# A change to a kernel

A Trainium2 kernel in raw Bass. Each change is traced through the code before it is run; then its result is given, and at the end why.

## The inputs

From the reference program:

~~~python
kernel_name = 'mk_xattn_ffn_d1_seqx_r4_c5d6ed'
~~~

The reference program's inputs, by name, type and shape:

~~~text
x: float32 [4, 512, 256]
ctx_1024: float32 [4, 512, 256]
L0_xattn_wq: float32 [256, 256]
L0_xattn_bq: float32 [256]
L0_xattn_wk: float32 [256, 256]
L0_xattn_bk: float32 [256]
L0_xattn_wv: float32 [256, 256]
L0_xattn_bv: float32 [256]
L0_xattn_wo: float32 [256, 256]
L0_xattn_bo: float32 [256]
L0_ffn_positions: int32 [256]
L0_ffn_theta: float32 [32]
L0_ffn_gamma1: float32 [256]
L0_ffn_gamma2: float32 [256]
L0_ffn_q_w: float32 [256, 1024]
L0_ffn_q_b: float32 [1024]
L0_ffn_k_w: float32 [256, 1024]
L0_ffn_k_b: float32 [1024]
L0_ffn_v_w: float32 [256, 1024]
L0_ffn_v_b: float32 [1024]
L0_ffn_o_w: float32 [1024, 256]
L0_ffn_o_b: float32 [256]
L0_ffn_router_w: float32 [256, 31]
L0_ffn_router_b: float32 [31]
L0_ffn_sh_w1: float32 [256, 256]
L0_ffn_sh_b1: float32 [256]
L0_ffn_sh_w2: float32 [256, 256]
L0_ffn_sh_b2: float32 [256]
L0_ffn_re_w1: float32 [31, 256, 256]
L0_ffn_re_b1: float32 [31, 256]
L0_ffn_re_w2: float32 [31, 256, 256]
L0_ffn_re_b2: float32 [31, 256]
~~~

## The kernel

This version passes the check below. Parts that the changes do not touch are left out, as marked.

~~~python
from contextlib import ExitStack
import numpy as np
import concourse.bass as bass
from concourse import mybir
from concourse.alu_op_type import AluOpType as ALU
F32 = mybir.dt.float32
F32R = mybir.dt.float32r
BF16 = mybir.dt.bfloat16
I32 = mybir.dt.int32
U32 = mybir.dt.uint32
ACT = mybir.ActivationFunctionType
AX = mybir.AxisListType
P = 128
B, S, D = 4, 512, 256
TOK = B * S
TILES = TOK // P
SB = S // P
DC = D // P
H = 16
D1 = D // H
D2 = 64
W2 = H * D2
QUADS = B * H // 4
E = 31
TOPK = 3
FF = 256
# ... lines 27 to 37 left out
KCOL = [0, 512, 1024, 896]
KLEN = [S - P * kb for kb in range(SB)]
PCOLS = sum(KLEN)
# ... lines 41 to 48 left out
    def sb(self, name, shape, dt=F32):
        return self.stack.enter_context(self.nc.sbuf_tensor(f"{self.tag}_{name}", shape, dt))
    def ps(self, name, cols=512):
        return self.stack.enter_context(self.nc.psum_tensor(f"{self.tag}_{name}", [P, cols], F32))
    def sem(self, name):
        self.sems.append(self.nc.alloc_semaphore(f"{self.tag}_{name}"))
        return self.sems[-1]
def interleaved(x):
    return x.rearrange("t d n -> d t n")
def make_identities(nc, c):
    a = Alloc(nc, "const")
    c.ident = c.sb("ident", [P, P])
    c.ident_r = c.sb("ident_r", [P, P], F32R)
    c.mask_qk = c.sb("mask_qk", [P, S])
    with a.stack:
        filled, shaped, turned = a.sem("filled"), a.sem("shaped"), a.sem("turned")
        block = a.stack.enter_context(nc.Block())
        @block.gpsimd
        def _(pool):
            pool.memset(c.ident[:, :], 0.0).then_inc(filled, 1)
            pool.memset(c.mask_qk[:, :], 0.0).then_inc(filled, 1)
# ... lines 70 to 75 left out
        def _(dve):
            dve.wait_ge(shaped, 1)
            dve.tensor_scalar(c.ident_r[:, :], c.ident[:, :], -1.0, None, ALU.mult).then_inc(turned, 1)
            dve.wait_ge(turned, 1)
            dve.wait_ge(shaped, 2)
def project1(nc, c, t):
    a = Alloc(nc, "p1")
    with a.stack:
# ... lines 84 to 94 left out
        qb = [a.ps(f"qb{i}") for i in range(2)]
# ... lines 96 to 105 left out
        counted, turned, theta_in, reduced, sine = (a.sem(n) for n in ("counted", "turned", "theta_in", "reduced", "sine"))
        theta, angle, whole, turn = a.sb("theta", [P, 1]), a.sb("angle", [P, S]), a.sb("whole", [P, S]), a.sb("turn", [P, 2, S])
# ... lines 108 to 121 left out
        def _(sp):
# ... lines 123 to 131 left out
            for u in range(4 * B):
# ... lines 133 to 135 left out
                for n, src in enumerate((high, low, high) if is_q else (high, high, low)):
                    sp.dma_start(dst[n], src[:, u % 4, :].bitcast(F32)).then_inc(stack_out[u % 4], 16)
# ... lines 138 to 146 left out
        def _(act):
# ... lines 148 to 151 left out
            act.dma_start(bv[:, :], t["L0_xattn_bv"].to_broadcast([P, D])).then_inc(w_in, 16)
            act.wait_ge(w_in, 16 * 6)
            act.activation(bq4[:, :], bq[:, :], ACT.Copy, scale=SCALE).then_inc(bq_scaled, 1)
            def turned_ctx(b):
                for k in range(DC):
                    n = DC * b + k
                    act.wait_ge(c_turned, n + 1)
                    act.activation(cT[:, k, S * b:S * b + S], tb[n % 2][:, :], ACT.Copy).then_inc(c_copied, 1)
            def unit(u):
# ... lines 161 to 166 left out
                act.activation(full[:, u % 4, :], qb[u % 2][:, :], ACT.Identity,
                               bias=(bq4 if is_q else bk)[:, m:m + 1], scale=SCALE if is_q else 1.0).then_inc(qk_full, 1)
# ... lines 169 to 181 left out
            for n, table in enumerate((c.sin, c.cos)):
                act.wait_ge(reduced, n + 1)
                act.activation(table[:, :], turn[:, n, :], ACT.Sin).then_inc(sine, 1)
            act.wait_ge(sine, 2)
            for table, scaled in ((c.sin, c.sin_q), (c.cos, c.cos_q)):
                act.activation(scaled[:, :], table[:, :], ACT.Copy, scale=D2 ** -0.5)
        @block.tensor
        def _(pe):
            def turn(src, banks, b, copied, turned):
                for k in range(DC):
                    n = DC * b + k
                    if n >= 2:
                        pe.wait_ge(copied, n - 1)
                    for s in range(SB):
                        mm = pe.transpose(banks[n % 2][:, P * s:P * s + P], src[:, SB * b + s, P * k:P * k + P],
                                          c.ident[:, :])
                    mm.then_inc(turned, 1)
            def unit(u, w, src):
# ... lines 200 to 202 left out
                for k in range(DC):
                    mm = pe.matmul(qb[u % 2][:, :], w[:, k, P * m:P * m + P], src[:, k, S * b:S * b + S],
# ... lines 205 to 216 left out
            turn(ctx_in, tb[0:2], 0, c_copied, c_turned)
            for b in range(B):
# ... lines 219 to 225 left out
                if b + 1 < B:
                    pe.wait_ge(c_in[b + 1], 16)
                    turn(ctx_in, tb[0:2], b + 1, c_copied, c_turned)
                pe.wait_ge(xl_ready, SB * (b + 1))
                turn(xl, tb[2:4], b, x_copied, x_turned)
# ... lines 231 to 234 left out
        def _(dve):
            def angles():
                dve.wait_ge(counted, 1)
                dve.tensor_copy(angle[:, :], count[:, :]).then_inc(turned, 1)
                dve.wait_ge(theta_in, 64)
                dve.wait_ge(turned, 1)
                dve.tensor_scalar(angle[:, :], angle[:, :], theta[:, 0:1], None, ALU.mult).then_inc(turned, 1)
                dve.wait_ge(turned, 2)
                n = 2
                for i, quarter in enumerate((0.0, 0.25)):
                    tr = turn[:, i, :]
                    steps = [lambda: dve.tensor_scalar(whole[:, :], angle[:, :], 1.0 / TWO_PI, quarter, ALU.mult, ALU.add),
                             lambda: dve.tensor_scalar(whole[:, :], whole[:, :], ROUNDER, None, ALU.add),
                             lambda: dve.tensor_scalar(whole[:, :], whole[:, :], -ROUNDER, None, ALU.add),
                             lambda: dve.scalar_tensor_tensor(out=tr, in0=whole[:, :], scalar=-TWO_PI_1, in1=angle[:, :],
                                                              op0=ALU.mult, op1=ALU.add),
                             lambda: dve.scalar_tensor_tensor(out=tr, in0=whole[:, :], scalar=-TWO_PI_2, in1=tr,
                                                              op0=ALU.mult, op1=ALU.add),
                             lambda: dve.scalar_tensor_tensor(out=tr, in0=whole[:, :], scalar=-TWO_PI_3, in1=tr,
                                                              op0=ALU.mult, op1=ALU.add),
                             lambda: dve.tensor_scalar(tr, tr, TWO_PI * quarter, PI_BELOW, ALU.add, ALU.min)]
                    for s in steps:
                        s().then_inc(turned, 1)
                        n += 1
                        dve.wait_ge(turned, n)
                    dve.tensor_scalar(tr, tr, -PI_BELOW, None, ALU.max).then_inc(reduced, 1)
            def norm(b):
# ... lines 262 to 266 left out
                tiles = slice(SB * b, SB * b + SB)
# ... lines 268 to 270 left out
                dve.reciprocal(rstd[:, 2, tiles], rstd[:, 1, tiles]).then_inc(norm_step, 1)
                dve.wait_ge(norm_step, 2 * b + 2)
                for i in range(SB * b, SB * b + SB):
                    dve.tensor_scalar(xl[:, i, :], x[:, i, :], mv[:, i, 0:1], rstd[:, 2, i:i + 1],
                                      ALU.subtract, ALU.mult).then_inc(xl_ready, 1)
# ... lines 276 to 305 left out
def attention1(nc, c, t):
    a = Alloc(nc, "a1")
    HEADS = B * H
    PASSES = HEADS // 8
# ... lines 310 to 312 left out
    with a.stack:
        qm, km, zero = c.qm1, c.km1, c.zero
        vals = a.sb("vals", [P, 2, SB, 4, 32])
        probs = a.sb("probs", [P, 8, PCOLS])
# ... lines 317 to 319 left out
        sc = [a.ps(f"sc{i}") for i in range(3)]
# ... lines 321 to 326 left out
        scored, reduced, turned, row_set, st_done, exp_done, masked = (a.sem(n) for n in (
            "scored", "reduced", "turned", "row_set", "st_done", "exp_done", "masked"))
        pv_done, o_copied, first_in, inverted = (a.sem(n) for n in ("pv_done", "o_copied", "first_in", "inverted"))
        block = a.stack.enter_context(nc.Block())
        def ge(eng, sem, it, per_pass, const):
            if not isinstance(it, int):
                assert PEELED * per_pass + const > 0
                eng.wait_ge(sem, per_pass * it + const)
            elif per_pass * it + const > 0:
                eng.wait_ge(sem, per_pass * it + const)
# ... lines 337 to 344 left out
        def there(it, r):
            return not isinstance(it, int) or 0 <= 8 * it + r < HEADS
        @block.sync
        def _(sp):
            def load_stacks(it, j):
                for r in range(4 * j, 4 * j + 4):
                    ge(sp, st_done, it, 24, 3 * (r - 8) + 3)
                    head = slice(D1 * r, D1 * r + D1)
                    sp.dma_start(qm[0:SP1, r, :].bitcast(F32), interleaved(t["qs1"][it][:, head, :])).then_inc(loaded[r], 16)
                    sp.dma_start(km[0:SP1, r, :].bitcast(F32), interleaved(t["ks1"][it][:, head, :])).then_inc(loaded[r], 16)
                    sp.dma_start(qm[KR:KR + 1, r, :].bitcast(F32), zero[:, :]).then_inc(loaded[r], 16)
            def load_values(it, j):
                ge(sp, pv_done, it, 8, 4 * j - 4)
                src = t["vs1"][2 * it + j].rearrange("(kb p) d -> p kb d", p=P)
                sp.dma_start(vals[:, j % 2, :, :, :].rearrange("p kb h d -> p kb (h d)"), src).then_inc(v_loaded[j % 2], 16)
            def store_quad(it, j):
                ge(sp, o_copied, it, 2, j + 1)
                sp.dma_start(t["o1"][2 * it + j].rearrange("h d n -> (h d) n"), osb[:, j % 2, :]).then_inc(stored[j % 2], 16)
            def next_stage():
                for sl in range(2):
                    sp.wait_ge(stored[sl], 16 * SB // 2)
                for m in range(DC):
                    heads = t["o1"][2 * m:2 * m + 2].rearrange("q h d n -> (q h) d n")
                    sp.dma_start(c.rT[:, 0, m, :], heads[:, D1:D1 + 1, :].to_broadcast([8, D1, S])).then_inc(first_in, 16)
                    sp.dma_start(c.oT[:, 0, m, :], heads[:, 0:D1, :]).then_inc(first_in, 16)
                sp.dma_start(c.wo[:, :, :], t["L0_xattn_wo"].rearrange("(k p) n -> p k n", p=P)).then_inc(c.small_in, 16)
                sp.dma_start(c.bo[:, :], t["L0_xattn_bo"].to_broadcast([P, D])).then_inc(c.small_in, 16)
                sp.dma_start(c.g1[:, :], t["L0_ffn_gamma1"].to_broadcast([P, D])).then_inc(c.small_in, 16)
# ... lines 373 to 383 left out
            inputs_stored(PEELED * 8 // H)
# ... lines 385 to 403 left out
        def _(pool):
            def select(cols):
                pool.nop(nofuse=True)
                return pool.affine_select(out=cols, in_=cols, compare_op=ALU.is_ge, fill=0.0, base=0,
                                          pattern=[[0, cols.shape[1]], [1, P]], channel_multiplier=-1)
            def step(it, r):
                if there(it, r - 2):
                    h = r - 2
                    for n, (lo, hi) in enumerate(((0, P), (S, S + P), (KCOL[3], KCOL[2] + P))):
                        ge(pool, exp_done, it, 24, 3 * h + n + 1)
                        select(probs[:, h % 8, lo:hi].rearrange("p (b n) -> p b n", n=P)).then_inc(masked, 1)
            steps(pool, step, HEADS + 1)
            for m in range(DC):
                pool.wait_ge(inverted, m + 1)
                pool.tensor_tensor(c.oT[:, 0, m, :], c.oT[:, 0, m, :], c.rT[:, 0, m, :], ALU.mult).then_inc(c.o_scaled, 1)
        @block.tensor
        def _(pe):
            def score(out, sl, qb, n):
                return pe.matmul(out, qm[:, sl, P * qb:P * qb + P], km[:, sl, 0:n], start=True, stop=True)
            def shifted(sl, kb):
                return pe.matmul(st[:, KCOL[kb]:KCOL[kb] + KLEN[kb]], km[:, sl, P * kb:P * kb + P], qm[:, sl, P * kb:S],
                                 start=True, stop=True)
            def values(n, kb):
                for hq in range(4):
                    mm = pe.matmul(ob[32 * hq:32 * hq + 32, P * kb:S], vals[:, n % 2, kb, hq, :],
                                   probs[:, (4 * n + hq) % 8, KCOL[kb]:KCOL[kb] + KLEN[kb]],
                                   start=(kb == 0), stop=(kb == 3), tile_position=(0, 32 * hq))
                return mm
            def step(it, r):
                new, old, mid, late = there(it, r), there(it, r - 2), there(it, r - 1), there(it, r - 6)
                h, sl, osl = r - 2, r % 8, (r - 2) % 8
                if new:
                    pe.wait_ge(loaded[r], 16 * NLOAD * (it + 1))
                    ge(pe, reduced, it, 24, 3 * r - 2)
                    score(sc[0][:, :], sl, 3, S).then_inc(scored, 1)
                    ge(pe, reduced, it, 24, 3 * r - 1)
                    score(sc[2][:, 0:2 * P], sl, 1, 2 * P).then_inc(scored, 1)
                if old:
                    ge(pe, row_set, it, 8, r - 1)
                    ge(pe, exp_done, it, 24, 3 * (h - 1) + 1)
                    shifted(osl, 0).then_inc(st_done, 1)
                    ge(pe, exp_done, it, 24, 3 * (h - 1) + 2)
                    shifted(osl, 1)
                if late:
# ... lines 448 to 451 left out
                    if j == 0:
                        ge(pe, o_copied, it, 2, n)
                if old:
                    shifted(osl, 3).then_inc(st_done, 1)
                if late:
                    values(n, j).then_inc(pv_done, 1)
                if mid:
                    ge(pe, reduced, it, 24, 3 * (r - 1) + 3)
                    ge(pe, row_set, it, 8, r - 1)
                    for qb in range(SB):
                        mm = pe.matmul(mrow[0:1, P * qb:P * qb + P], mxr[:, (r - 1) % 2, qb:qb + 1], c.ident_r[:, :],
                                       start=True, stop=True)
                    mm.then_inc(turned, 1)
                if new:
                    ge(pe, reduced, it, 24, 3 * r)
                    score(sc[1][:, 0:3 * P], sl, 2, 3 * P)
                    score(sc[1][:, 3 * P:S], sl, 0, P).then_inc(scored, 1)
                if old:
                    ge(pe, exp_done, it, 24, 3 * h)
                    shifted(osl, 2).then_inc(st_done, 1)
            pe.wait_ge(c.rows1, 4)
            steps(pe, step, HEADS + 5)
        @block.scalar
        def _(act):
            def step(it, r):
                def exps(u):
                    h = r - 2
                    ge(act, st_done, it, 24, 3 * h + u + 1)
                    lo, hi = S * u, min(S * u + S, PCOLS)
                    act.activation(probs[:, h % 8, lo:hi], st[:, lo:hi], ACT.Exp).then_inc(exp_done, 1)
                if there(it, r - 2):
                    ge(act, pv_done, it, 8, 4 * ((r - 10) // 4) + 4)
                    exps(0)
                    exps(1)
                if there(it, r - 1):
                    h = r - 1
                    ge(act, turned, it, 8, h + 1)
                    act.activation(qm[KR:KR + 1, h % 8, :], mrow[0:1, :], ACT.Copy).then_inc(row_set, 1)
# ... lines 490 to 495 left out
                if p % 4 == 3 and there(it, p):
                    n = p // 4
                    ge(act, pv_done, it, 8, p + 1)
                    ge(act, stored[n % 2], it, 16, 16 * (n // 2))
                    act.activation(osb[:, n % 2, :], ob[:, :], ACT.Copy).then_inc(o_copied, 1)
            steps(act, step, HEADS + 5)
        @block.vector
        def _(dve):
            def largest(it, r, src, qb):
                n = P * qb + P
                dve.nop(nofuse=True)
                return dve.tensor_tensor_reduce(
                    out=junk[:, JUNK[qb]:JUNK[qb] + n], in0=src, in1=c.mask_qk[:, S - n:S], scale=1.0, scalar=-3e38,
                    op0=ALU.add, op1=ALU.max, accum_out=mxr[:, r % 2, qb:qb + 1])
            def step(it, r):
                if there(it, r):
                    ge(dve, turned, it, 8, r - 1)
                    ge(dve, scored, it, 24, 3 * r + 1)
                    largest(it, r, sc[0][:, :], 3).then_inc(reduced, 1)
                    ge(dve, scored, it, 24, 3 * r + 2)
                    largest(it, r, sc[2][:, 0:2 * P], 1).then_inc(reduced, 1)
                    ge(dve, scored, it, 24, 3 * r + 3)
                    largest(it, r, sc[1][:, 0:3 * P], 2)
                    largest(it, r, sc[1][:, 3 * P:S], 0).then_inc(reduced, 1)
            steps(dve, step, HEADS - 1)
            dve.wait_ge(first_in, 32 * DC)
            for m in range(DC):
                dve.reciprocal(c.rT[:, 0, m, :], c.rT[:, 0, m, :]).then_inc(inverted, 1)
def attention2(nc, c, t):
# ... lines 525 to 547 stand in the diff
        def ge(eng, sem, n):
            if n > 0:
                eng.wait_ge(sem, n)
        def rows(qb):
            return slice(JUNK[qb], JUNK[qb] + P * qb + P)
        @block.sync
        def _(sp):
            def load_head(h):
                ge(sp, scored, 3 * (h - SLOTS) + 3)
                cols = slice(32 * (h % 4), 32 * (h % 4) + 32)
                quad_q, quad_k = t["qs2"][h // 4], t["ks2"][h // 4]
                sl = h % SLOTS
                for dst, src in ((ka[0:D2, sl, :], quad_k[0]), (km[0:D2, sl, :], quad_k[1]),
                                 (qa[0:D2, sl, :], quad_q[0]), (qa[D2:P, sl, :], quad_q[1])):
                    sp.dma_start(dst.bitcast(F32), interleaved(src[:, cols, :])).then_inc(loaded[sl], 16)
            def load_values(n):
                ge(sp, pv_done, 2 * (n - VR) + 2)
                sp.dma_start(vals[:, n % VR, :, :, :].rearrange("p kb h d -> p kb (h d)"),
                             t["vs2"][n].rearrange("(kb p) d -> p kb d", p=P)).then_inc(v_loaded[n % VR], 16)
            def inputs_stored(batches):
                for i in range(4):
# ... lines 569 to 576 stand in the diff
                load_head(2 * p)
# ... lines 578 to 604 stand in the diff
                sl, n = h % SLOTS, P * qb + P
                pe.matmul(out[:, 0:n], qa[:, sl, P * qb:n], ka[:, sl, 0:n], start=True, stop=False)
# ... lines 607 to 613 stand in the diff
                for kb in kbs:
# ... lines 615 to 621 stand in the diff
            for r in range(HEADS + TURN + 2):
                u, p, half = r - TURN, (r - TURN - 2) // 2, r % 2
                if head(r):
                    pe.wait_ge(loaded[r % SLOTS], 64 * (r // SLOTS + 1))
                    pe.wait_ge(doubled, r + 1)
# ... lines 627 to 642 stand in the diff
                    score(sc[1][:, 3 * P:S], r, 0).then_inc(scored, 1)
                if 0 <= p < PAIRS:
# ... lines 645 to 658 stand in the diff
                u, h, p = r - TURN - 1, r - 1, (r - TURN - 4) // 2
# ... lines 660 to 672 stand in the diff
        @block.vector
        def _(dve):
# ... lines 675 to 700 stand in the diff
                if head(r):
# ... lines 702 to 709 stand in the diff
    def add(self, instruction, by=1):
        self.n += by
        instruction.then_inc(self.sem, by)
        return self.n
def inverse_root(dve, r, cols, tick, rooted, n):
    v, root, inv, out = (r[:, i, cols] for i in range(4))
    dve.wait_ge(rooted, n)
    k = tick.add(dve.reciprocal(inv, root))
    dve.wait_ge(tick.sem, k)
    k = tick.add(dve.tensor_mul(out, inv, inv))
    dve.wait_ge(tick.sem, k)
    k = tick.add(dve.tensor_mul(out, out, v))
    dve.wait_ge(tick.sem, k)
    k = tick.add(dve.tensor_scalar(out, out, -0.5, 1.5, ALU.mult, ALU.add))
    dve.wait_ge(tick.sem, k)
    k = tick.add(dve.tensor_mul(out, out, inv))
    dve.wait_ge(tick.sem, k)
def project2(nc, c, t):
    a = Alloc(nc, "p2")
    with a.stack:
        oT, rT, x, wo, bo, g1, bqk, bv = c.oT, c.rT, c.x, c.wo, c.bo, c.g1, c.bqk, c.bv
        srec = a.sb("srec", [(B - 1) * H, S])
        x1, xn = a.sb("x1", [P, 2, SB, D]), a.sb("xn", [P, 2, SB, D])
        sq = a.sb("sq", [P, D])
        stats, mv = a.sb("stats", [P, TILES, 6]), a.sb("mv", [P, TILES, 2])
        r1, r2 = a.sb("r1", [P, 4, TILES]), a.sb("r2", [P, 4, TILES])
# ... lines 736 to 773 left out
        def _(sp):
            sp.dma_start(srec[:, :], t["o1"][SB:, :, D1, :].rearrange("q h n -> (q h) n")).then_inc(s_in, 16)
            def load(b):
# ... lines 777 to 780 left out
                for m in range(DC):
# ... lines 782 to 788 left out
                    sp.dma_start(rT[:, b % 2, m, :], heads.to_broadcast([8, D1, S])).then_inc(o_in[b], 16)
            def store(b):
                sp.wait_ge(xn_done, SB * (b + 1))
                for src, name in ((x1, "x1"), (xn, "xn")):
                    sp.dma_start(t[name][SB * b:SB * b + SB].rearrange("s p d -> p s d"), src[:, b % 2, :, :])\
# ... lines 794 to 823 left out
        def _(act):
            def high_weight(i):
                act.activation(wh[i][:, :, :], c.wqkv[:, i, :, :], ACT.Copy).then_inc(split_h, 1)
            def aside(b, n):
                cols = slice(SB * b, SB * b + SB)
                if n == 3:
                    act.wait_ge(root_asked, 2 * b + 1)
                    act.activation(r1[:, 1, cols], r1[:, 0, cols], ACT.Sqrt).then_inc(rooted, 1)
                if n == 4:
# ... lines 833 to 835 left out
                    for i in range(SB):
                        m = SB * b + i
                        act.activation(xn[:, b % 2, i, :], x1[:, b % 2, i, :], ACT.Identity, bias=shift[:, m:m + 1],
                                       scale=r1[:, 3, m:m + 1]).then_inc(xf_done, 1)
                    for i in range(SB):
# ... lines 841 to 844 left out
                        act.activation(sq[:, :], xn[:, b % 2, i, :], ACT.Square, accum_out=ssum[:, m:m + 1]).then_inc(squared, 1)
                if n == 5:
                    act.wait_ge(root_asked, 2 * b + 2)
                    act.activation(r2[:, 1, cols], r2[:, 0, cols], ACT.Sqrt).then_inc(rooted, 1)
            def parts(b):
                for k in range(DC):
                    act.wait_ge(t_done, DC * b + k + 1)
                    act.activation(xh[:, k, b % 2, :], op[k][:, :], ACT.Copy).then_inc(h_copied, 1)
            def value_half(n):
# ... lines 854 to 857 left out
                act.activation(vout[:, i % 2, S * half:S * half + S], vb[half][:, :], ACT.Copy).then_inc(v_full, 1)
            def rotated_high(u):
                if u >= ROT:
                    act.wait_ge(u_out[u % ROT], 64 * (u // ROT))
                for half in range(2):
                    act.wait_ge(rotated, 2 * u + half + 1)
                    act.activation(roth[:, u % ROT, half, :], rot[:, u % ROT, half, :], ACT.Copy).then_inc(rot_high, 1)
# ... lines 865 to 881 left out
        def _(pe):
# ... lines 883 to 894 left out
            def turn(b):
                pe.wait_ge(xn_done, SB * (b + 1))
                for k in range(DC):
                    for i in range(SB):
                        mm = pe.transpose(op[k][:, P * i:P * i + P], xn[:, b % 2, i, P * k:P * k + P], c.ident[:, :])
                    mm.then_inc(t_done, 1)
            def unit(u):
# ... lines 902 to 906 left out
                for half in range(2):
                    cols = slice(2 * P * g + P * half, 2 * P * g + P * half + P)
                    bank = ub[2 * (u % 2) + half]
                    n = 0
                    for k in range(DC):
                        for wt, xt in ((wh[i], xh), (wh[i], xlo), (wl[i], xh)):
                            mm = pe.matmul(bank[:, :], wt[:, k, cols], xt[:, k, b % 2, :], start=(n == 0), stop=(n == 5))
                            n += 1
                mm.then_inc(unit_done, 1)
            def value_half(n):
                i, half = n // 2, n % 2
                b, cols = i // SB, slice(S * half, S * half + S)
                toks = slice(P * (i % SB), P * (i % SB) + P)
# ... lines 920 to 924 left out
                pe.matmul(vb[half][:, :], ones[:, :], bvp[:, cols], start=True, stop=False)
                for k in range(DC):
                    for xt, wt in ((xh, wh[2]), (xh, wl[2]), (xlo, wh[2])):
                        mm = pe.matmul(vb[half][:, :], xt[:, k, b % 2, toks], wt[:, k, cols], start=False,
# ... lines 929 to 931 left out
            turn(0)
            for b in range(B):
                pe.wait_ge(parts_done, DC * (b + 1))
                for n in range(UNITS):
                    unit(UNITS * b + n)
                    if n == UNITS - 1 and b + 1 < B:
                        turn(b + 1)
# ... lines 939 to 942 left out
        def _(pool):
            def aside(b, n):
                if n == 0:
                    pool.wait_ge(o_in[b], 16 * 2 * DC)
                    for m in range(DC):
                        pool.tensor_tensor(oT[:, b % 2, m, :], oT[:, b % 2, m, :], rT[:, b % 2, m, :], ALU.mult).then_inc(c.o_scaled, 1)
# ... lines 949 to 981 left out
        def _(dve):
            tick = Tally(tick_s)
            def aside(b, n):
                cols = slice(SB * b, SB * b + SB)
# ... lines 986 to 1000 left out
                if n == 3:
                    dve.tensor_scalar(r1[:, 0, cols], mv[:, cols, 1], EPS, None, ALU.add).then_inc(root_asked, 1)
                if n == 4:
                    dve.wait_ge(root_asked, 2 * b + 1)
                    inverse_root(dve, r1, cols, tick, rooted, 2 * b + 1)
                    dve.scalar_tensor_tensor(out=shift[:, cols], in0=mv[:, cols, 0], scalar=-1.0, in1=r1[:, 3, cols],
                                             op0=ALU.mult, op1=ALU.mult).then_inc(shifted, 1)
                if n == 5:
                    dve.wait_ge(squared, SB * (b + 1))
                    dve.tensor_scalar(r2[:, 0, cols], ssum[:, cols], 1.0 / D, EPS, ALU.mult, ALU.add).then_inc(root_asked, 1)
                if n == 6:
                    dve.wait_ge(root_asked, 2 * b + 2)
                    inverse_root(dve, r2, cols, tick, rooted, 2 * b + 2)
                    for i in range(SB):
                        m = SB * b + i
                        dve.scalar_tensor_tensor(out=xn[:, b % 2, i, :], in0=xn[:, b % 2, i, :], scalar=r2[:, 3, m:m + 1],
                                                 in1=g1[:, :], op0=ALU.mult, op1=ALU.mult).then_inc(xn_done, 1)
# ... lines 1018 to 1021 left out
            def unit(u):
# ... lines 1023 to 1025 left out
                for n, (half, table) in enumerate(((0, cos), (1, sin), (0, sin), (1, cos))):
                    if u >= 2:
                        dve.wait_ge(rotated, 2 * (u - 2) + n // 2 + 1)
                    dve.scalar_tensor_tensor(out=prod[:, u % 2, n, :], in0=ub[2 * (u % 2) + half][:, :],
                                             scalar=bqk[:, is_k, 2 * g + half:2 * g + half + 1], in1=table[:, :],
                                             op0=ALU.add, op1=ALU.mult).then_inc(prods, 1)
# ... lines 1032 to 1039 left out
            dve.reciprocal(srec[:, :], srec[:, :]).then_inc(srec_done, 1)
# ... lines 1041 to 1055 left out
def mix(nc, c, t):
    a = Alloc(nc, "mx")
    with a.stack:
        CH = W2 // P
        oT, ow = c.o2, c.ow
        ob, g2, sb2 = (a.sb(n, [P, D]) for n in ("ob", "g2", "sb2"))
        rb, sb1 = a.sb("rb", [P, E]), a.sb("sb1", [P, FF // P])
# ... lines 1063 to 1065 left out
        ssum, r2 = a.sb("ssum", [P, TILES]), a.sb("r2", [P, 4, TILES])
        anT = a.sb("anT", [P, DC, S])
        hid = a.sb("hid", [P, FF // P, S])
        op, tp, hp, yp = ([a.ps(f"{n}{i}") for i in range(2)] for n in ("op", "tp", "hp", "yp"))
# ... lines 1070 to 1079 left out
        TURN = CH - 3
# ... lines 1081 to 1106 left out
        def _(act):
# ... lines 1108 to 1110 left out
            for dst, name in ((ob, "L0_ffn_o_b"), (g2, "L0_ffn_gamma2"), (sb2, "L0_ffn_sh_b2"), (rb, "L0_ffn_router_b")):
                act.dma_start(dst[:, :], t[name].to_broadcast([P, dst.shape[1]])).then_inc(small_in, 16)
# ... lines 1113 to 1116 left out
            def pre(b):
                for i in range(SB):
# ... lines 1119 to 1123 left out
                    act.activation(an[:, b % 2, i, :], ao[:, b % 2, i, :], ACT.Square, accum_out=ssum[:, n:n + 1]).then_inc(squared, 1)
                act.wait_ge(root_asked, b + 1)
                cols = slice(SB * b, SB * b + SB)
                act.activation(r2[:, 1, cols], r2[:, 0, cols], ACT.Sqrt).then_inc(rooted, 1)
            def post(b):
                for k in range(DC):
# ... lines 1130 to 1132 left out
                    act.activation(anT[:, k, :], tp[k][:, :], ACT.Copy).then_inc(t_copied, 1)
# ... lines 1134 to 1145 left out
        def _(pe):
            def turn(b):
                pe.wait_ge(an_done, SB * (b + 1))
                if b:
                    pe.wait_ge(l_done, b)
                else:
                    pe.wait_ge(small_in, 16 * NSMALL)
                for k in range(DC):
                    for i in range(SB):
                        mm = pe.transpose(tp[k][:, P * i:P * i + P], an[:, b % 2, i, P * k:P * k + P], c.ident[:, :])
                    mm.then_inc(t_done, 1)
# ... lines 1157 to 1213 left out
        def _(dve):
# ... lines 1215 to 1222 left out
            def norm(b):
                cols = slice(SB * b, SB * b + SB)
                dve.wait_ge(squared, SB * (b + 1))
                dve.tensor_scalar(r2[:, 0, cols], ssum[:, cols], 1.0 / D, EPS, ALU.mult, ALU.add).then_inc(root_asked, 1)
                dve.wait_ge(root_asked, b + 1)
                inverse_root(dve, r2, cols, tick, rooted, b + 1)
                for i in range(SB):
                    n = SB * b + i
                    dve.scalar_tensor_tensor(out=an[:, b % 2, i, :], in0=ao[:, b % 2, i, :], scalar=r2[:, 3, n:n + 1],
                                             in1=g2[:, :], op0=ALU.mult, op1=ALU.mult).then_inc(an_done, 1)
# ... lines 1233 to 1241 left out
            def logits(b):
                dve.wait_ge(l_mul, b + 1)
                dve.tensor_tensor(c.logits[:, SB * b:SB * b + SB, :],
                                  tp[0][:, 0:32 * SB].rearrange("p (i e) -> p i e", e=32)[:, :, 0:E],
                                  rb[:, :].rearrange("p (o e) -> p o e", o=1).to_broadcast([P, SB, E]), ALU.add).then_inc(l_done, 1)
# ... lines 1247 to 1261 left out
def route(nc, c, t):
    a = Alloc(nc, "rt")
    with a.stack:
        IX = NT + 2
        lg, ex, pos = (a.sb(n, [P, TILES, E]) for n in ("lg", "ex", "pos"))
        mx, tot, inv = (a.sb(n, [P, TILES]) for n in ("mx", "tot", "inv"))
# ... lines 1268 to 1292 left out
        def over_tiles(x, n=TILES):
            return x.rearrange("p (o e) -> p o e", o=1).to_broadcast([P, n, E])
        def over_experts(x):
            return x.rearrange("p (i o) -> p i o", o=1).to_broadcast([P, TILES, E])
        def by_pool(n):
            return n % 3 == 2
        def make_hot_tile(eng, n):
            k, i = n // TILES, n % TILES
            return eng.tensor_scalar(hot_tile[:, n % 4, :], row_nof[:, 0:NT], tilef[:, k, i:i + 1], t_nof[:, i:i + 1],
                                     ALU.is_equal, ALU.mult)
# ... lines 1303 to 1335 left out
        def _(pe):
# ... lines 1337 to 1346 left out
            pe.matmul(row_b[0:1, 0:P], of_tile[:, :], c.ident[:, :], start=True, stop=True).then_inc(rowed, 1)
# ... lines 1348 to 1353 left out
        def _(dve):
# ... lines 1355 to 1357 left out
            then(dve.tensor_reduce(mx[:, :], c.logits[:, :, :], AX.X, ALU.max))
            dve.tensor_tensor(lg[:, :, :], c.logits[:, :, :], over_experts(mx[:, :]), ALU.subtract).then_inc(l_ready, 1)
            dve.wait_ge(set_up, 10)
            for dst, src in ((e_nof, e_no), (j_nof, j_no), (t_nof, t_no), (row_nof, row_no), (p_nof, p_no)):
                dve.tensor_copy(dst[:, :], src[:, :]).then_inc(numbers, 1)
            dve.wait_ge(exped, 1)
            then(dve.tensor_reduce(tot[:, :], ex[:, :, :], AX.X, ALU.add))
            then(dve.reciprocal(inv[:, :], tot[:, :]))
            then(dve.tensor_tensor(ex[:, :, :], ex[:, :, :], over_experts(inv[:, :]), ALU.mult))
# ... lines 1367 to 1381 left out
            then(dve.tensor_tensor(over[:, :, :], counts[:, :].rearrange("p (e o) -> p e o", o=1).to_broadcast([P, E, TILES]),
                                   j_nof[:, :].rearrange("p (o j) -> p o j", o=1).to_broadcast([P, E, TILES]), ALU.is_gt))
            then(dve.tensor_reduce(nt[:, :], over[:, :, :], AX.X, ALU.add))
            then(dve.tensor_tensor(spread[:, :, :], tri[:, :, :], over_tiles(nt[:, :], E), ALU.mult))
# ... lines 1386 to 1390 left out
            then(dve.tensor_scalar(start[:, :], start[:, :], float(P), None, ALU.mult))
            then(dve.tensor_tensor(pos[:, :, :], rank_b[:, 0:TILES * E].rearrange("p (i e) -> p i e", e=E),
                                   over_tiles(start[:, :]), ALU.add))
            for k in range(TOPK):
                n = tick.add(dve.tensor_tensor(picked[:, k, :, :], oh[:, k, :, :], pos[:, :, :], ALU.mult))
# ... lines 1396 to 1402 left out
            then(dve.scalar_tensor_tensor(out=slotf[:, :, :], in0=rowf[:, :, :], scalar=float(NT), in1=tilef[:, :, :],
                                          op0=ALU.mult, op1=ALU.add))
# ... lines 1405 to 1418 left out
def experts(nc, c, t):
    a = Alloc(nc, "ex")
    with a.stack:
# ... lines 1422 to 1432 left out
        id_set, turned, x_copied, w_copied, h_mul, h_done, y_mul, y_copied = (a.sem(n) for n in (
            "id_set", "turned", "x_copied", "w_copied", "h_mul", "h_done", "y_mul", "y_copied"))
        block = a.stack.enter_context(nc.Block())
        def ge(eng, sem, it, per_pass, const):
            if not isinstance(it, int):
                assert PEELED * per_pass + const > 0
                eng.wait_ge(sem, per_pass * it + const)
            elif per_pass * it + const > 0:
                eng.wait_ge(sem, per_pass * it + const)
# ... lines 1442 to 1453 left out
        def _(pool):
            def step(it, r):
                sl = r % 4
                ge(pool, turned, it, 4, r - 3)
# ... lines 1458 to 1472 left out
        def _(pe):
            def step(it, r):
                if there(it, r):
# ... lines 1476 to 1478 left out
                    for k in range(DC):
                        mm = pe.transpose(tb[r % 2][:, P * k:P * k + P], xg[:, sl, P * k:P * k + P], c.ident[:, :])
                    mm.then_inc(turned, 1)
# ... lines 1482 to 1503 left out
        def _(act):
            def step(it, r):
# ... lines 1506 to 1513 left out
                if there(it, r - 2):
# ... lines 1515 to 1517 left out
                    act.activation(y[:, n % 4, :], yb[n % 2][:, 0:D], ACT.Copy).then_inc(y_copied, 1)
            steps(act, step, NT + 1)
        @block.vector
        def _(dve):
            def step(it, r):
# ... lines 1523 to 1525 left out
                ge(dve, turned, it, 4, r + 1)
# ... lines 1527 to 1529 left out
def combine(nc, c, t, out):
    a = Alloc(nc, "cb")
    with a.stack:
# ... lines 1533 to 1553 left out
        def _(pe):
            pe.wait_ge(gate_ready, 1)
            for b in range(B):
                if b >= 2:
                    pe.wait_ge(g_copied, b - 1)
                for i in range(SB):
                    mm = pe.transpose(gt_b[b % 2][0:E, P * i:P * i + P], gate[:, SB * b + i, :], c.ident[:, :])
# ... lines 1561 to 1568 left out
        def _(act):
            for b in range(B):
                act.wait_ge(g_turned, b + 1)
                act.activation(gateT[:, S * b:S * b + S], gt_b[b % 2][0:E, :], ACT.Copy).then_inc(g_copied, 1)
        @block.vector
        def _(dve):
            tick = Tally(tick_s)
            for k in range(TOPK):
                gates = c.gates[:, :, k:k + 1].to_broadcast([P, TILES, E])
                n = tick.add(dve.tensor_tensor(picked[:, k, :, :], c.oh[:, k, :, :], gates, ALU.mult))
# ... lines 1579 to 1581 left out
            for i in range(TILES):
                dve.wait_ge(b_mul, i + 1)
                dve.tensor_add(c.base[:, i, :], c.base[:, i, :], bb[i % 2][:, 0:D]).then_inc(summed, 1)
                dve.wait_ge(gathered[i % RING], 16 * TOPK * (i // RING + 1))
                for k in range(TOPK):
                    dve.wait_ge(summed, ADDS * i + k + 1)
                    dve.scalar_tensor_tensor(out=c.base[:, i, :], in0=y[:, i % RING, k, :], scalar=c.gates[:, i, k:k + 1],
                                             in1=c.base[:, i, :], op0=ALU.mult, op1=ALU.add).then_inc(summed, 1)
        @block.sync
        def _(sp):
            sp.dma_start(b2[:, :], t["L0_ffn_re_b2"]).then_inc(b2_in, 16)
            for i in range(TILES):
                sp.wait_ge(summed, ADDS * (i + 1))
                sp.dma_start(out[i // SB, P * (i % SB):P * (i % SB) + P, :], c.base[:, i, :]).then_inc(out_s, 16)
            sp.wait_ge(out_s, 16 * TILES)
NAMES = ["x", "ctx_1024", "L0_xattn_wq", "L0_xattn_bq", "L0_xattn_wk", "L0_xattn_bk", "L0_xattn_wv",
         "L0_xattn_bv", "L0_xattn_wo", "L0_xattn_bo", "L0_ffn_theta", "L0_ffn_gamma1", "L0_ffn_gamma2",
         "L0_ffn_q_w", "L0_ffn_q_b", "L0_ffn_k_w", "L0_ffn_k_b", "L0_ffn_v_w", "L0_ffn_v_b", "L0_ffn_o_w",
         "L0_ffn_o_b", "L0_ffn_router_w", "L0_ffn_router_b", "L0_ffn_sh_w1", "L0_ffn_sh_b1", "L0_ffn_sh_w2",
         "L0_ffn_sh_b2", "L0_ffn_re_w1", "L0_ffn_re_b1", "L0_ffn_re_w2", "L0_ffn_re_b2"]
def program(nc, t, out):
    def scratch(name, shape, dt=F32):
        t[name] = nc.dram_tensor(name, shape, dt).ap()
    scratch("qs1", (B * H // 8, 3, P, S))
    scratch("ks1", (B * H // 8, 3, P, S))
    scratch("vs1", (QUADS, S, 4 * 2 * D1))
    scratch("o1", (QUADS, 4, 32, S))
# ... lines 1609 to 1614 stand in the diff
    scratch("x1", (TILES, P, D))
    scratch("xn", (TILES, P, D))
    c = Alloc(nc, "keep")
    c.keep = c
    with c.stack:
        c.w1_loads = DC * B + 1
        c.w1_in, c.w2_in, c.wqkv_in = c.sem("w1_in"), c.sem("w2_in"), c.sem("wqkv_in")
        c.small_in, c.o_scaled, c.ow_in = (c.sem(n) for n in ("small_in", "o_scaled", "ow_in"))
        c.stack_out = [c.sem(f"stack_out{i}") for i in range(4)]
        c.v1_out = [c.sem(f"v1_out{i}") for i in range(4)]
        c.u_out = [c.sem(f"u_out{i}") for i in range(4)]
        c.v2_out, c.resid_out = ([c.sem(f"{n}{i}") for i in range(2)] for n in ("v2_out", "resid_out"))
        make_identities(nc, c)
        rope = Alloc(nc, "rope")
        with rope.stack:
            c.cos, c.sin, c.cos_q, c.sin_q = (rope.sb(n, [P, S]) for n in ("cos", "sin", "cos_q", "sin_q"))
            c.oT = rope.sb("oT", [P, 2, DC, S])
            c.rot, c.roth = rope.sb("rot", [P, 4, 2, S]), rope.sb("roth", [P, 4, 2, S], F32R)
            c.vout = rope.sb("vout", [P, 4 * W2])
            c.qm1, c.km1 = rope.sb("qm1", [P, 8, S], F32R), rope.sb("km1", [P, 8, S], F32R)
            c.zero, c.rows1 = rope.sb("zero", [1, S]), rope.sem("rows1")
            project1(nc, c, t)
            c.wqkv = rope.sb("wqkv", [P, 3, DC, W2])
            c.rT = rope.sb("rT", [P, 2, DC, S])
# ... lines 1639 to 1644 left out
        o2_w2 = c.sb("o2_w2", [P, B * H // 2 * S])
        c.o2 = o2_w2[:, :].rearrange("p (g n) -> p g n", n=S)
# ... lines 1647 to 1660 left out
def kernel(**inputs):
# ... lines 1662 to 1666 left out
    for n in ("L0_ffn_q_w", "L0_ffn_k_w", "L0_ffn_q_b", "L0_ffn_k_b"):
        w = x[n].reshape(-1, 4, 4, D2 // 2, 2)
# ... lines 1669 to 1684 left out
~~~

## The check

Each version is built for the chip and then run in the instruction-level simulator with its race detector on. The run must end, and the outputs must be finite and agree with the reference within bounds. A version can fail by a data race, a semaphore race, a deadlock, NaN or inf, wrong values, a read of memory that it has not written, or a refusal by the build. The simulator fills memory that was never written with NaN and refuses most reads of bytes that still belong to an earlier tile.

## Change 1, to the kernel above

~~~diff
--- before.py
+++ after.py
@@ -525,23 +525,27 @@
     a = Alloc(nc, "a2")
     HEADS = B * H
     PAIRS = HEADS // 2
-    SLOTS, SM, PR, PT, VR = 8, 2, 4, 4, 3
-    TURN = 4
+    SLOTS, SM, PR, PT, VR, RR = 8, 2, 4, 4, 3, 6
+    TURN, LATE = 4, 22
+    GROUPS = HEADS // 8
+    TCOL = [0, 512, 1024, 1280]
+    TCOLS = TCOL[3] + KLEN[3]
     with a.stack:
         qa, ka, km = (a.sb(n, [P, SLOTS, S], F32R) for n in ("qa", "ka", "km"))
         vals = a.sb("vals", [P, VR, SB, 4, D2])
-        sm, probs, pt = a.sb("sm", [P, SM, PCOLS]), a.sb("probs", [P, PR, PCOLS]), a.sb("pt", [P, PT, PCOLS])
-        mx, neg = a.sb("mx", [P, 2, SB]), a.sb("neg", [P, 2, SB])
-        sums, inv = a.sb("sums", [P, PR, SB]), a.sb("inv", [P, PR, SB])
+        sm, probs, pt = a.sb("sm", [P, SM, PCOLS]), a.sb("probs", [P, PR, PCOLS]), a.sb("pt", [P, PT, TCOLS])
+        neg, sums, inv = a.sb("neg", [P, 2, SB]), a.sb("sums", [P, 2, 8 * SB]), a.sb("inv", [8 * SB, 2, P])
+        rb = a.sb("rb", [P, RR, S])
         sc = [a.ps(f"sc{i}") for i in range(3)]
         tp = a.ps("tp", 1536)
         ob = [a.ps(f"ob{i}") for i in range(2)]
         loaded = [a.sem(f"loaded{i}") for i in range(SLOTS)]
         v_loaded = [a.sem(f"v_loaded{i}") for i in range(VR)]
-        zeroed, doubled, scored, reduced, negated, exp_done = (a.sem(n) for n in (
-            "zeroed", "doubled", "scored", "reduced", "negated", "exp_done"))
-        inverted, normed, turned, t_dve, t_act, pv_done, o_copied = (a.sem(n) for n in (
-            "inverted", "normed", "turned", "t_dve", "t_act", "pv_done", "o_copied"))
+        r_in = [a.sem(f"r_in{i}") for i in range(RR)]
+        zeroed, doubled, scored, reduced, exp_done, s_turned = (a.sem(n) for n in (
+            "zeroed", "doubled", "scored", "reduced", "exp_done", "s_turned"))
+        inverted, inv_out, turned, t_dve, t_act, pv_done, o_copied, scaled = (a.sem(n) for n in (
+            "inverted", "inv_out", "turned", "t_dve", "t_act", "pv_done", "o_copied", "scaled"))
         block = a.stack.enter_context(nc.Block())
         def head(h):
             return 0 <= h < HEADS
@@ -569,8 +573,19 @@
                     sp.wait_ge(c.u_out[i], 64 * 2 * batches)
                 for i in range(2):
                     sp.wait_ge(c.v2_out[i], 16 * 2 * batches)
+            def spread_sums(g):
+                sp.wait_ge(inverted, g + 1)
+                sp.dma_start(t["r2"][g], inv[:, g % 2, :]).then_inc(inv_out, 16)
+                sp.wait_ge(inv_out, 16 * (g + 1))
+                for p in range(4 * g, 4 * g + 4):
+                    ge(sp, scaled, p - RR + 1)
+                    for hh in range(2):
+                        src = t["r2"][g, SB * (2 * (p % 4) + hh):SB * (2 * (p % 4) + hh) + SB, :].rearrange("(o s) n -> o (s n)", o=1)
+                        sp.dma_start(rb[D2 * hh:D2 * hh + D2, p % RR, :], src.to_broadcast([D2, S])).then_inc(r_in[p % RR], 16)
             inputs_stored(1)
             for p in range(PAIRS):
+                if p % 4 == 1 and p >= 9:
+                    spread_sums((p - 9) // 4)
                 if p == H // 2:
                     inputs_stored(B)
                     sp.dma_start(c.ow[:, :, :], t["L0_ffn_o_w"].rearrange("(k p) n -> p k n", p=P)).then_inc(c.ow_in, 16)
@@ -578,27 +593,26 @@
                 load_head(2 * p + 1)
                 if p % 2:
                     load_values(p // 2)
+            for g in range(GROUPS - 2, GROUPS):
+                spread_sums(g)
         @block.gpsimd
         def _(pool):
             def double(h):
                 sl = h % SLOTS
                 pool.wait_ge(loaded[sl], 64 * (h // SLOTS + 1))
                 ge(pool, doubled, h)
-                ge(pool, normed, 4 * (h - 5) + 4)
+                ge(pool, scaled, (h - LATE + 1) // 2)
                 pool.tensor_copy(ka[D2:P, sl, :], ka[0:D2, sl, :].bitcast(F32)).then_inc(doubled, 1)
-            def normalise(h):
-                pool.wait_ge(doubled, min(h + 5, HEADS))
-                pool.wait_ge(inverted, h + 1)
-                for qb in (3, 1, 2, 0):
-                    part = probs[:, h % PR, rows(qb)]
-                    pool.tensor_scalar(part, part, inv[:, h % PR, qb:qb + 1], None, ALU.mult).then_inc(normed, 1)
-            double(0)
-            double(1)
-            for r in range(HEADS + 2):
-                if head(r + 2):
-                    double(r + 2)
-                if head(r - 2):
-                    normalise(r - 2)
+            def scale(p):
+                pool.wait_ge(doubled, min(2 * p + LATE + 1, HEADS))
+                pool.wait_ge(r_in[p % RR], 32 * (p // RR + 1))
+                pool.wait_ge(o_copied, p + 1)
+                pool.tensor_tensor(c.o2[:, p, :], c.o2[:, p, :], rb[:, p % RR, :], ALU.mult).then_inc(scaled, 1)
+            for h in range(HEADS + LATE):
+                if head(h):
+                    double(h)
+                if h % 2 == 0 and h >= LATE:
+                    scale((h - LATE) // 2)
         @block.tensor
         def _(pe):
             def score(out, h, qb):
@@ -607,7 +621,7 @@
                 return pe.matmul(out[:, 0:n], qa[:, sl, P * qb:n], km[:, sl, 0:n], start=False, stop=True)
             def turn(h, kb):
                 for qb in range(kb, SB):
-                    col = KCOL[kb] + P * (qb - kb)
+                    col = TCOL[kb] + P * (qb - kb)
                     mm = pe.transpose(tp[:, col:col + P], probs[:, h % PR, JUNK[qb] + P * kb:JUNK[qb] + P * kb + P], c.ident[:, :])
                 return mm
             def values(p, kbs):
@@ -615,7 +629,7 @@
                     for hh in range(2):
                         h = 2 * p + hh
                         mm = pe.matmul(ob[p % 2][D2 * hh:D2 * hh + D2, P * kb:S], vals[:, p // 2 % VR, kb, h % 4, :],
-                                       pt[:, h % PT, KCOL[kb]:KCOL[kb] + KLEN[kb]],
+                                       pt[:, h % PT, TCOL[kb]:TCOL[kb] + KLEN[kb]],
                                        start=(kb == 0), stop=(kb == 2), tile_position=(0, D2 * hh))
                 return mm
             pe.wait_ge(zeroed, 1)
@@ -627,16 +641,20 @@
                     ge(pe, reduced, 3 * (r - 1) + 1)
                     score(sc[0], r, 3).then_inc(scored, 1)
                 if head(u):
-                    pe.wait_ge(normed, 4 * u + 4)
+                    pe.wait_ge(exp_done, 4 * u + 4)
                     ge(pe, t_dve, 2 * (u - 1) + 1)
                     turn(u, 0).then_inc(turned, 1)
+                if head(r) or r == HEADS + 2:
+                    ge(pe, reduced, min(3 * (r - 1) + 2, 3 * HEADS))
+                if r % 8 == 2 and r > 8:
+                    g = (r - 10) // 8
+                    pe.wait_ge(exp_done, 32 * g + 32)
+                    pe.transpose(sc[2][0:8 * SB, 3 * P:S], sums[:, g % 2, :], c.ident[:, :]).then_inc(s_turned, 1)
                 if head(r):
-                    ge(pe, reduced, 3 * (r - 1) + 2)
                     score(sc[2], r, 1).then_inc(scored, 1)
                 if head(u):
                     ge(pe, t_dve, 2 * (u - 1) + 2)
-                    turn(u, 1)
-                    turn(u, 3).then_inc(turned, 1)
+                    turn(u, 1).then_inc(turned, 1)
                 if head(r):
                     ge(pe, reduced, 3 * (r - 1) + 3)
                     score(sc[1], r, 2)
@@ -645,14 +663,15 @@
                     if half == 0:
                         pe.wait_ge(v_loaded[p // 2 % VR], 16 * (p // 2 // VR + 1))
                         pe.wait_ge(t_dve, 2 * (2 * p + 1) + 2)
+                        pe.wait_ge(t_act, 2 * p + 2)
                         ge(pe, o_copied, p - 1)
                         values(p, (0, 3))
                     else:
-                        pe.wait_ge(t_act, 2 * p + 2)
                         values(p, (1, 2)).then_inc(pv_done, 1)
                 if head(u):
                     ge(pe, t_act, u)
-                    turn(u, 2).then_inc(turned, 1)
+                    turn(u, 2)
+                    turn(u, 3).then_inc(turned, 1)
         @block.scalar
         def _(act):
             for r in range(HEADS + TURN + 3):
@@ -660,13 +679,16 @@
                 if head(u):
                     act.wait_ge(turned, 3 * u + 3)
                     ge(act, pv_done, (u - PT) // 2 + 1)
-                    act.activation(pt[:, u % PT, KCOL[2]:PCOLS], tp[:, KCOL[2]:PCOLS], ACT.Copy).then_inc(t_act, 1)
+                    act.activation(pt[:, u % PT, TCOL[2]:TCOLS], tp[:, TCOL[2]:TCOLS], ACT.Copy).then_inc(t_act, 1)
                 if head(h):
-                    act.wait_ge(negated, h + 1)
+                    act.wait_ge(reduced, 3 * h + 3)
                     ge(act, turned, 3 * (h - PR) + 3)
+                    if h % 8 == 0:
+                        ge(act, s_turned, h // 8 - 1)
                     for qb in (3, 1, 2, 0):
                         act.activation(probs[:, h % PR, rows(qb)], sm[:, h % SM, rows(qb)], ACT.Exp, bias=neg[:, h % 2, qb:qb + 1],
-                                       accum_out=sums[:, h % PR, qb:qb + 1]).then_inc(exp_done, 1)
+                                       scale=-1.0, accum_out=sums[:, h // 8 % 2, SB * (h % 8) + qb:SB * (h % 8) + qb + 1])\
+                           .then_inc(exp_done, 1)
                 if r % 2 == 0 and 0 <= p < PAIRS:
                     act.wait_ge(pv_done, p + 1)
                     act.activation(c.o2[:, p, :], ob[p % 2][:, :], ACT.Copy).then_inc(o_copied, 1)
@@ -675,26 +697,30 @@
             def largest(h, src, qb):
                 n = P * qb + P
                 dve.nop(nofuse=True)
-                return dve.tensor_tensor_reduce(out=sm[:, h % SM, rows(qb)], in0=src[:, 0:n], in1=c.mask_qk[:, S - n:S], scale=1.0,
-                                                scalar=-3e38, op0=ALU.add, op1=ALU.max, accum_out=mx[:, h % 2, qb:qb + 1])
+                return dve.tensor_tensor_reduce(out=sm[:, h % SM, rows(qb)], in0=src[:, 0:n], in1=c.mask_qk[:, S - n:S], scale=-1.0,
+                                                scalar=3e38, op0=ALU.add, op1=ALU.min, accum_out=neg[:, h % 2, qb:qb + 1])
             def turned_copy(u, n):
                 dve.wait_ge(turned, 3 * u + n + 1)
                 ge(dve, pv_done, (u - PT) // 2 + 1)
-                dve.tensor_copy(pt[:, u % PT, S * n:S * n + S], tp[:, S * n:S * n + S]).then_inc(t_dve, 1)
+                cols = slice(TCOL[n], TCOL[n] + KLEN[n])
+                dve.tensor_copy(pt[:, u % PT, cols], tp[:, cols]).then_inc(t_dve, 1)
             dve.memset(km[D2:P, :, :].bitcast(F32), 0.0).then_inc(zeroed, 1)
             for r in range(HEADS + TURN):
-                u, h = r - TURN, r - 2
+                u = r - TURN
                 if head(r):
                     dve.wait_ge(scored, 3 * r + 1)
                     ge(dve, exp_done, 4 * (r - SM) + 4)
                     largest(r, sc[0], 3).then_inc(reduced, 1)
-                if head(h):
-                    dve.wait_ge(exp_done, 4 * h + 4)
-                    dve.reciprocal(inv[:, h % PR, :], sums[:, h % PR, :]).then_inc(inverted, 1)
                 if head(u):
                     turned_copy(u, 0)
                 if head(r):
                     dve.wait_ge(scored, 3 * r + 2)
+                if r % 8 == 2 and r > 8:
+                    g = (r - 10) // 8
+                    dve.wait_ge(s_turned, g + 1)
+                    ge(dve, inv_out, 16 * (g - 1))
+                    dve.reciprocal(inv[:, g % 2, :], sc[2][0:8 * SB, 3 * P:S]).then_inc(inverted, 1)
+                if head(r):
                     largest(r, sc[2], 1).then_inc(reduced, 1)
                 if head(u):
                     turned_copy(u, 1)
@@ -702,8 +728,6 @@
                     dve.wait_ge(scored, 3 * r + 3)
                     largest(r, sc[1], 2)
                     largest(r, sc[1][:, 3 * P:S], 0).then_inc(reduced, 1)
-                    dve.wait_ge(reduced, 3 * r + 3)
-                    dve.tensor_scalar(neg[:, r % 2, :], mx[:, r % 2, :], -1.0, None, ALU.mult).then_inc(negated, 1)
 class Tally:
     def __init__(self, sem):
         self.sem, self.n = sem, 0
@@ -1609,6 +1633,7 @@
     scratch("qs2", (QUADS, 2, 2, P, S))
     scratch("ks2", (QUADS, 2, 2, P, S))
     scratch("vs2", (QUADS, S, 4 * D2))
+    scratch("r2", (B * H // 8, 8 * SB, P))
     scratch("an", (TOK, D))
     scratch("ye", (P * NT, D))
     scratch("r1", (QUADS, 4, S))
~~~

### Trace

1. The diff, hunk by hunk.
- Setup: adds RR=6, LATE=22, GROUPS=8, TCOL=[0,512,1024,1280] and TCOLS=1408. `pt` widens to 1408 columns. `mx` goes. `sums` becomes [128,2,32], `inv` becomes [32,2,128], and `rb` [128,6,512] is new. New semaphores are `r_in[6]`, `s_turned`, `inv_out`, `scaled`; `negated` and `normed` go.
- SP: `spread_sums` sends `inv` to DRAM `r2` and broadcasts it into `rb`.
- Pool: `normalise` on `probs` is replaced by `scale` on `c.o2`.
- PE: columns move to TCOL, `turned` increments are regrouped, and a transpose of `sums` goes into `sc[2]` columns 384:512.
- ACT: waits on `reduced`, uses scale -1, and `accum_out` goes into grouped `sums`.
- DVE: scale -1 with min straight into `neg`; `reciprocal` now reads PSUM.
- Program: scratch `r2` is (8,32,128).

2. PSUM and the new columns. `sc` 3 + `tp` 3 + `ob` 2 = 8 banks, unchanged. In `tp`, kb 0 fills 0:512, kb 1 512:896, kb 2 1024:1280 and kb 3 1280:1408. Bank 2 now holds kb 2 and 3 together, and no transpose crosses a bank. ACT copies 1024:1408 and DVE copies 0:512 and 512:896, so every column of `pt` that `values` reads is written, and the gap 896:1024 is never read.

3. `turned` per head: `turn(u, 0)`, `turn(u, 1)`, and `turn(u, 3)` after `turn(u, 2)`, so still 3. DVE waits 3u+1 and 3u+2, ACT 3u+3. Overwrites of the banks wait `t_dve` 2(u-1)+1, 2(u-1)+2 and `t_act` u. Each bank has one reader, and that reader's increment is awaited.

4. Does moving `pe.wait_ge(t_act, 2 * p + 2)` to half 0 close a cycle? Half 0 of p runs at PE r=2p+6. ACT copies u=2p+1 at its r=2p+6, first in that iteration, on `turned` 3(2p+1)+3, from PE r=2p+5. The preceding ACT iteration needs `reduced` for head 2p+4 (DVE r=2p+4) and `turned` for head 2p (PE r=2p+4). Its last `o_copied` needs pair p-2, at PE r=2p+3. All come earlier. The last pair, p=31, runs at r=68 and 69, ACT copies u=63 at r=68, and `o_copied` 32 comes at r=70, inside range(71). No cycle.

5. Sign change. `tensor_tensor_reduce(... scale=-1.0, scalar=3e38, op0=ALU.add, op1=ALU.min ...)` gives sm = -(score+mask) and neg = -max if scale applies after op0. ACT then computes exp(-sm + neg) = exp(score+mask-max), by the ScalarE formula func(scale*in + bias). If scale multiplied in0 alone the mask would have the wrong sign; the Trainium skill does not say which. The removed `dve.tensor_scalar(neg...)` is consistent with the former reading. This stays a small risk.

6. Removing `negated`: ACT waits `reduced` 3h+3, raised by the last of four `largest`, and the VectorE queue is strict FIFO, so the unmarked qb=2 one lies before it. `neg[:, h % 2]` and `sm[:, h % 2]` are rewritten only after `exp_done` 4(r-2)+4, all four readers. Head 0 has nothing to wait for.

7. Sums transpose. PE r=10,18,...,66 give g=0..7. Wait `exp_done` 32g+32 is heads 0..8g+7, which at r=10 means head 7, exped at ACT r=8. All 32 columns SB*(h%8)+qb are then written. The input is [128,32] and the output [32,128] fp32, in bank `sc[2]`, whose previous reader is done by `reduced` 3(r-1)+2. At r=66 the wait is min(197,192)=192, and the `r == HEADS + 2` clause reaches it.

8. Does the following score erase the transpose? `score(sc[2], r, 1)` writes columns 0:256 with start=True. The PSUM page of the Trainium skill says only the bits of the bank are cleared while unwritten bytes keep their data, so 384:512 survive. DVE waits `scored` 3r+2 and `s_turned` g+1 before reading; the next PE write to that bank waits `reduced` 3r+2, raised after the reciprocal. No collision.

9. Reuse of `sums`: group k is first written by head 8k under `s_turned` k-1, meaning groups 0..k-2 are transposed. Group k-2's transpose is at PE r=8k-6, before ACT r=8k+1. Reuse of `inv`: DVE waits `inv_out` 16(g-1), the store of g-2. Both hold.

10. `spread_sums(g)` runs at p=9,13,...,29 for g=0..5, then 6 and 7 after the loop. It waits `inverted` g+1, from DVE r=8g+10, while heads through 8g+17 are already loaded. The store is awaited with `inv_out` 16(g+1) before the DRAM read, and only one store is in flight. Row 4*(2*(p%4)+hh)+qb is head 8g+2(p%4)+hh, and (s n) flattens to the query index, matching `o2` columns; the 64-partition halves match `ob`.

11. `rb` reuse and deadlock. `ge(sp, scaled, p - RR + 1)` at p=4g+3 asks for 4g-2, pairs through 4g-3. Pool runs `scale(4g-3)` at h=8g+16, after `double(8g+16)`, whose head is loaded. For g=2: SP at p=17, pairs through 5, Pool h=32, heads through 33 loaded. `scale(5)` needs `r_in[5]`=32 from group 1, already sent, and `o_copied` 6 from ACT r=18. In the other direction, `scale(4g)` at h=8g+22 needs spread g, which comes before head 8g+18 is loaded and needs only PE r=8g+10. No cycle.

12. Pool counts. `double(h)` waits `scaled` (h-21)//2: h=23 and 24 ask 1, given at h=22. `scale(p)` waits `doubled` min(2p+23,64), just issued. The last h used is 84, p=31, below 86. `r_in` takes 32 per use, and the next use of a slot is behind `scaled`, so increments of two uses cannot mix. Both operands are SBUF fp32, legal for GpSimd.

13. Removing normalisation leaves `probs` written by ACT and read by PE only; PE waits `exp_done` 4u+4, and ACT's reuse waits `turned` 3(h-4)+3. Row sums are at least 1, so scaling `o2` later is equivalent and finite.

14. Space. Attention2: qa, ka, km 49152; vals 12288; sm 10240; probs 20480; pt 22528; neg 32; sums 256; inv 1024; rb 12288: 128288. With `o2_w2` 65536, constants 3072 and `c.ow` 8192 that is 205088, against about 212992 usable. Other kept tensors are left out (lines 1639 to 1660), so the full total cannot be formed; growth is about 15 KiB. This is the main residual risk.

15. Weighing. Every visible chain closes. The riskiest new access is the reciprocal of `sc[2][0:32, 384:512]` beside the score in that bank, closed by `dve.wait_ge(s_turned, g + 1)`, the `scored` wait, and the PE wait on `reduced`. Remaining doubts are unseen SBUF residents and the position of `scale`. A pass is expected.

Verdict before the run: it passes the check (chance of passing: 86 in 100).

### Result

The version passed the check. It also gave the right result on a Trainium2 chip.

## Why change 1 passed

A near version deadlocked:

~~~text
DeadlockException: Deadlock detected!
simulate(): machine quiescent with 5 timeline(s) still parked — deadlock:
  The program has branches, so an instruction said to be still to come may never run.
  Core 0: PE is stuck at I-7955 (EventSemaphore, just before kernel.py:652): a2_reduced (Sem142) is 192 and must be >= 197. Everything found on this core that adds to it has run; DVE I-13147 (ISA, kernel.py:700) is the last in program order.
[cut]
~~~

From that version to this one:

~~~diff
--- before.py
+++ after.py
@@ -646,5 +646,5 @@
                     turn(u, 0).then_inc(turned, 1)
                 if head(r) or r == HEADS + 2:
-                    ge(pe, reduced, 3 * (r - 1) + 2)
+                    ge(pe, reduced, min(3 * (r - 1) + 2, 3 * HEADS))
                 if r % 8 == 2 and r > 8:
                     g = (r - 10) // 8
~~~

The tail of the sums transpose was the easiest place to break. Each head adds 3 to `reduced`, so 64 heads end at 192. The last group is transposed at PE trip 66, where no head is scored any more but `r == HEADS + 2` still asks for the wait. The near version's `ge(pe, reduced, 3 * (r - 1) + 2)` asks there for 3 * 65 + 2 = 197. Its message shows exactly that: PE stuck, `a2_reduced` at 192, needing 197, with every found increment run.

The line that holds is `ge(pe, reduced, min(3 * (r - 1) + 2, 3 * HEADS))`, which asks for 192. It still protects the bank: head 63's `largest(r, sc[2], 1)` raises `reduced` to 191, so at 192 its read of `sc[2]` is over before the transpose writes columns 384 to 511. DVE then waits `s_turned` 8 before the last reciprocal. The rule, that a wait must not exceed the total its semaphore ever reaches, comes from the code's counts and the message.

In earlier groups the score into the same bank leaves the transposed columns intact: by the Trainium skill's PSUM page, a start flag clears bits over the bank and not data. The simulator run passed; the chip gave the right result separately.

The trace in hindsight. The forecast was right. Step 7 decided it: it computed 197 against 192 at trip 66 and named the clause that reaches the wait, which is the near version's fault. The pass settles two open doubts: step 5's reading that the -1 scale applies after the mask is added, and step 14's space total, for which lines were left out of the print. Step 5 rested on a guess about the instruction; step 14 on a sum that the printed lines could not show to be complete. Step 6 rested on VectorE queue order to cover the unmarked `largest`; the pass is consistent with it.

To carry over. When per-head work is batched into groups and the last group runs past the last head, compute each wait at that tail trip and compare it with the semaphore's final count; a capped wait must still cover the access it protects.
